# A change to a kernel

A Trainium2 kernel in raw Bass. Each change is traced through the code before it is run; then its result is given, and at the end why.

## The inputs

From the reference program:

~~~python
kernel_name = 'mk_macaron_d1_jaxref_r8_6294f9'
~~~

The reference program's inputs, by name, type and shape:

~~~text
L0_attn_u: float32 [2, 1024, 512]
L0_attn_Lambda_ri: float32 [64, 2]
L0_attn_p_ri: float32 [64, 2]
L0_attn_q_ri: float32 [64, 2]
L0_attn_Vc_ri: float32 [64, 64, 2]
L0_attn_Ct_ri: float32 [1, 64, 2]
L0_attn_Bp: float32 [64, 1]
L0_attn_D: float32 [1]
L0_attn_log_step: float32 [1]
L0_ffn_gate_q: int32 [1376, 512]
L0_ffn_gate_scale: float32 [1376]
L0_ffn_gate_A: float32 [512, 32]
L0_ffn_gate_B: float32 [32, 1376]
L0_ffn_up_q: int32 [1376, 512]
L0_ffn_up_scale: float32 [1376]
L0_ffn_up_A: float32 [512, 32]
L0_ffn_up_B: float32 [32, 1376]
L0_ffn_down_q: int32 [512, 1376]
L0_ffn_down_scale: float32 [512]
L0_ffn_down_A: float32 [1376, 32]
L0_ffn_down_B: float32 [32, 512]
~~~

## The kernel

This version passes the check below. Parts that the changes do not touch are left out, as marked.

~~~python
from contextlib import ExitStack
import concourse.bass as bass
from concourse import mybir
ALU = mybir.AluOpType
ACT = mybir.ActivationFunctionType
F32, F16, I32 = mybir.dt.float32, mybir.dt.float16, mybir.dt.int32
P = 128
Q_ZERO, Q_STEP, LR_SCALE, EPS = 7.5, 0.005, 0.02, 1e-5
Z_SCALE = 2.0 ** 11
A_SCALE = B_SCALE = 2.0 ** 8
P_SCALE = 2.0 ** 4
H_SCALE = 2.0 ** 2
CHUNKS = [(0, 2), (2, 5), (5, 8), (8, 11)]
def s4_macaron(nc, x_d, state_d, step_d, gq_d, uq_d, dq_d, scales_d, ds_d, a_d, b_d, da_d, db_d,
               omega_d, opk_d, tab_d, out_d):
    T, H = x_d.shape
    I = gq_d.shape[1]
    R = b_d.shape[0] // 4
    NS = state_d.shape[0]
    KH = H // P
    M = -(-I // P)
    LAST = I - (M - 1) * P
    SUBS = T // P
    TILES = T // 512
    TS = 4
    L = H
    rows = [P] * (M - 1) + [LAST]
    EVEN, ODD = (M + 1) // 2, M // 2
    x_v = x_d.rearrange("(s p) h -> p s h", p=P)
    out_v = out_d.rearrange("(s p) h -> p s h", p=P)
    def uses(n, m):
        return n * (EVEN if m % 2 == 0 else ODD) + m // 2
    with ExitStack() as ctx:
        def sb(name, shape, dt=F32):
            return ctx.enter_context(nc.sbuf_tensor(name, shape, dt))
        def sem(name):
            return ctx.enter_context(nc.semaphore(name))
        bank = [ctx.enter_context(nc.psum_tensor(f"bank{i}", [P, 512], F32)) for i in range(8)]
        X = sb("X", [P, SUBS, H])
        gq_raw = sb("gq_raw", [P, KH, I], I32)
        uq_raw = sb("uq_raw", [P, KH, I], I32)
        DQ = (M + 1) // 2
# ... lines 43 to 54 left out
        PT = sb("PT", [P, 2, 512], F16)
# ... lines 56 to 69 left out
        z16 = sb("z16", [P, TS, 2, H], F16)
        p_stack = sb("p_stack", [P, 2, 2, 4, R], F16)
        ident = sb("ident", [P, P])
        ident16 = sb("ident16", [P, P], F16)
        state = sb("state", [NS, 9 + 2 * NS])
        lam, pv, lv, bp, vct = (state[:, 0:2], state[:, 2:4],
# ... lines 76 to 84 left out
        vt = sb("vt", [NS, 2, 2])
        cs = sb("cs", [P, KH, 8])
        opk = sb("opk", [P, 2, KH])
        cw = sb("cw", [P, 16, KH])
        d_col = sb("d_col", [P, 1])
        ones = sb("ones", [1, P])
        k_max = sb("k_max", [1, 1])
        k_scale = sb("k_scale", [P, 3])
        work = sb("work", [P, 12, 512])
        raw_at = M - 2
        def parts(tensor, shapes, start=0):
            names = "pabc"[:len(tensor.shape)]
            flat = tensor[tuple(slice(start if i == 1 else 0, d) for i, d in enumerate(tensor.shape))]
            if len(tensor.shape) > 2:
                flat = flat.rearrange(f"{' '.join(names)} -> p ({' '.join(names[1:])})")
            flat = flat.bitcast(F32)
            pos, out = 0, []
            for n, *free in shapes:
                size = 1
                for d in free:
                    size *= d
                piece = flat[0:n, pos:pos + size]
                pos += size
                if len(free) > 1:
                    dims = "abc"[:len(free)]
                    piece = piece.rearrange(f"p ({' '.join(dims)}) -> p {' '.join(dims)}",
                                            **dict(zip(dims[1:], free[1:])))
                out.append(piece)
            return out
        tg, tu, g32, u32, silu, h32 = parts(work, [(P, 2, 512)] * 6)
        b_raw, a_raw = parts(work, [(P, 2, I), (P, KH, 2 * R)])
        da_raw, db_raw = parts(hT, [(P, M, R), (P, H)], start=raw_at)
        den, dsq, res = parts(dq_raw, [(NS, 2, L), (NS, 2, L), (NS, 2, L)])
        tab, omega_re = parts(gq_raw, [(P, 2, KH, L), (NS, 2, L)])
        phase, ptmp, toep, dtmp, dsum, czT = parts(
            uq_raw, [(P, 2, KH, P), (P, 2, P), (P, L), (P, 2, H), (P, H), (P, TS * H)])
        czs, cz16, toep16 = parts(gq_raw, [(P, 2, H), (P, TS * H), (P, L)])
        cz16 = cz16.bitcast(F16).rearrange("p (j a h) -> p j a h", j=TS, a=2)
        czT = czT.bitcast(F16).rearrange("p (j a k t) -> p j a k t", j=TS, a=2, k=KH)
        toep16 = toep16.bitcast(F16).rearrange("p (a m) -> p a m", a=2)
        s_x = [sem(f"x_sub{j}_loaded") for j in range(TS)]
        s_xrest = [sem(f"x_rest_part{c}_loaded") for c in range(2)]
        s_q = [sem(f"gate_up_chunk{c}_loaded") for c in range(len(CHUNKS))]
        s_dq = [sem(f"down_part{c}_loaded") for c in range(2)]
        s_scale_in = sem("gate_up_scales_loaded")
        s_step_in = sem("log_step_and_d_loaded")
        s_lr = sem("low_rank_a_loaded")
        s_lrb = [sem(f"low_rank_b_{g}_loaded") for g in ("gate", "up")]
        s_lrd = sem("low_rank_down_loaded")
        s_kin = sem("s4_inputs_loaded")
        s_tab = sem("tables_loaded")
        s_released = sem("transpose_released")
        s_out = sem("out_stored")
        s_const = sem("constants_ready")
# ... lines 139 to 164 left out
        class Ffn:
            def __init__(self):
                def s(what):
                    return sem(f"ffn_{what}")
                def two(what):
                    return [s(f"{what}_{b}") for b in range(2)]
                self.agg, self.var, self.rstd = s("ln_aggregated"), s("ln_var"), s("ln_rstd")
                self.zs, self.zhi, self.z16 = s("zs"), s("z_hi"), s("z16")
                self.tp0, self.xT0 = s("first_x_transposed"), s("first_xT_ready")
                self.xT = [s(f"xT_sub{j}_ready") for j in range(4)]
                self.p_mm, self.p_hi, self.p_stack = s("p_mm"), s("p_hi"), s("p_stack")
                self.p_t0, self.PT0 = s("first_p_transposed"), s("first_PT_ready")
                self.PT = two("PT_ready")
                self.pd_mm, self.pd_hi, self.pd_out = s("pd_mm"), s("pd_hi"), s("pd_ready")
                self.g_mm, self.gl_mm, self.u_mm, self.ul_mm = s("g_mm"), s("gl_mm"), s("u_mm"), s("ul_mm")
                self.tg, self.tu, self.g, self.u = two("tg"), two("tu"), two("g"), two("u")
                self.silu, self.h, self.hhi, self.hlo = two("silu"), two("h"), two("hhi"), two("hlo")
                self.d_mm, self.d_read = two("d_mm"), two("d_read")
                self.dl_mm, self.dsum, self.x_out = s("dl_mm"), s("dsum"), s("x_updated")
        f = Ffn()
        c_agg, c_var, c_rs, c_nb = (sem("conv_aggregated"), sem("conv_var"), sem("conv_rstd"),
                                    sem("conv_bias"))
        c_zs, c_zhi = sem("conv_zs"), sem("conv_z_hi")
        c_z16, c_z16_rest = sem("conv_first_z16"), sem("conv_other_z16")
        c_zT = [sem(f"conv_zT_{j}_ready") for j in range(TS)]
        c_mm = [sem(f"conv_mm_{b}") for b in range(2)]
        c_out = [sem(f"conv_out_{b}") for b in range(2)]
        LN_STEP = {TS - 1 + 2 * q: q for q in range(TS)}
        P_STEP = {2 * TS - 1 + 2 * q: q for q in range(TS)}
        def after(eng, semaphore, count):
            if not isinstance(count, int) or count > 0:
                eng.wait_ge(semaphore, count)
        def p_bank(n, j):
            return bank[4 + j % 3] if isinstance(n, int) and n == 0 else bank[1]
        def wait_z16(eng, i):
            if i < TS:
                eng.wait_ge(c_z16, i + 1)
            else:
                eng.wait_ge(c_z16_rest, i - TS + 1)
        block = ctx.enter_context(nc.Block())
        def at(s):
            return X[:, bass.ds(s, 1), :].rearrange("p a h -> p (a h)")
        @block.sync
        def _(sp):
# ... lines 209 to 212 left out
            for c, (m0, m1) in enumerate(CHUNKS):
                cols = slice(m0 * P, min(m1 * P, I))
                sp.dma_start(gq_raw[:, :, cols], gq_v[:, :, cols]).then_inc(s_q[c], 16)
                sp.dma_start(uq_raw[:, :, cols], uq_v[:, :, cols]).then_inc(s_q[c], 16)
                if c == 0:
                    for g in range(2):
# ... lines 219 to 227 left out
            sp.dma_start(opk[:, :, :], opk_d).then_inc(s_kin, 16)
            sp.dma_start(X[:, 2 * TS:SUBS, :], x_v[:, 2 * TS:SUBS, :]).then_inc(s_xrest[1], 16)
            sp.wait_ge(s_dcast, DQ)
            sp.dma_start(dq_raw[:, 0:M - 1 - DQ, :],
# ... lines 232 to 236 left out
            def transpose(n, what, j):
                cols = slice(j * P, (j + 1) * P)
                if what == "x":
                    sp.wait_ge(f.z16, n * TS + j + 1)
                    sp.sem_inc(s_released, 1)
                    sp.dma_start(xT[:, :, :, cols].rearrange("p a k t -> p (a k) t"),
                                 z16[:, j, :, :].rearrange("p a h -> p (a h)"), transpose=True)\
                        .then_inc(f.xT[j], 16)
                else:
                    sp.wait_ge(f.p_stack, n * TS + j + 1)
                    sp.sem_inc(s_released, 1)
                    sp.dma_start(PT[:, :, cols], p_stack[:, j % 2, :, :, :].rearrange("p g a r -> p (g a r)"),
                                 transpose=True).then_inc(f.PT[j % 2], 16)
            def transposes(n):
                sp.wait_ge(f.ul_mm, n * M)
                for what, j in ("x", 0), ("x", 1), ("x", 2), ("p", 0), ("x", 3), ("p", 1), ("p", 2), ("p", 3):
                    transpose(n, what, j)
            def conv_transposes(i):
                wait_z16(sp, i)
                if i >= TS:
                    sp.wait_ge(c_mm[i % 2], (i - TS) // 2 + 1)
                sp.dma_start(czT[:, i % TS, :, :, :].rearrange("p a k t -> p (a k) t"),
                             cz16[:, i % TS, :, :].rearrange("p a h -> p (a h)"), transpose=True)\
                    .then_inc(c_zT[i % TS], 16)
            with sp.Fori(1, TILES) as n:
                transposes(n)
            for i in range(TS):
                conv_transposes(i)
            for i in range(SUBS):
                if i + TS < SUBS:
                    conv_transposes(i + TS)
                if i - 1 in LN_STEP:
                    transpose(TILES, "x", LN_STEP[i - 1])
                if i in P_STEP:
                    transpose(TILES, "p", P_STEP[i])
            with sp.Fori(TILES + 1, 2 * TILES) as n:
                transposes(n)
            with sp.Fori(0, SUBS) as s:
                sp.wait_ge(f.x_out, s + (SUBS + 1))
                sp.dma_start(out_v[:, bass.ds(s, 1), :], X[:, bass.ds(s, 1), :]).then_inc(s_out, 16)
            sp.wait_ge(s_out, 16 * SUBS)
        @block.gpsimd
        def _(pool):
            pool.memset(minus_half[:, :], -0.5).then_inc(s_const, 1)
            pool.memset(ones[:, :], 1.0).then_inc(s_const, 1)
            pool.memset(ident[:, :], 0.0).then_inc(s_const, 1)
# ... lines 283 to 287 left out
            def ln_rstd(k, b):
                after(pool, f.zs, k - TS + 1)
                pool.wait_ge(f.var, k + 1)
                pool.tensor_tensor(rstd[:, b, :], veps[:, b, :], minus_half[:, 0:1], ALU.pow)\
                    .then_inc(f.rstd, 1)
            def cast_gate(c):
                cols = slice(CHUNKS[c][0] * P, min(CHUNKS[c][1] * P, I))
                pool.wait_ge(s_q[c], 32)
                pool.tensor_scalar(gw[:, :, cols], gq_raw[:, :, cols], -Q_ZERO, 1.0, ALU.add, ALU.mult)\
                    .then_inc(s_gcast, 1)
            def tile_rstds(n, subs=range(TS)):
                for j in subs:
                    ln_rstd(n * TS + j, j)
            steps = [0]
            def link(ins):
                steps[0] += 1
                ins.then_inc(s_kp, 1)
                pool.wait_ge(s_kp, steps[0])
            def s4_norms_real():
                pool.wait_ge(s_kin, 48)
                pool.wait_ge(s_exp, 1)
                pool.wait_ge(s_tab, 32)
                pool.tensor_scalar(nlam[:, :], lam, -1.0, None, ALU.mult)
                link(pool.tensor_scalar(a_step[:, 1:2], a_step[:, 0:1], 2.0, None, ALU.mult))
                link(pool.tensor_tensor(a_step[:, 2:3], nlam[:, 0:1], a_step[:, 1:2], ALU.subtract))
                pool.tensor_scalar(den[:, 0, :], omega_re[:, 0, :], a_step[:, 1:2], None, ALU.mult)
                pool.tensor_scalar(dsq[:, 0, :], omega_re[:, 1, :], nlam[:, 0:1], None, ALU.mult)
                link(pool.tensor_scalar(dsq[:, 1, :], omega_im[:, :], lam[:, 1:2], None, ALU.mult))
                link(pool.tensor_tensor(den[:, 0, :], den[:, 0, :], dsq[:, 0, :], ALU.add))
                link(pool.tensor_tensor(den[:, 0, :], den[:, 0, :], dsq[:, 1, :], ALU.add))
            def s4_norms_imag():
                pool.tensor_scalar(den[:, 1, :], omega_im[:, :], a_step[:, 2:3], None, ALU.mult)
                link(pool.tensor_scalar(dsq[:, 1, :], omega_re[:, 1, :], nlam[:, 1:2], None, ALU.mult))
                link(pool.tensor_tensor(den[:, 1, :], den[:, 1, :], dsq[:, 1, :], ALU.add))
                pool.tensor_tensor(dsq[:, 0, :], den[:, 0, :], den[:, 0, :], ALU.mult)
                link(pool.tensor_tensor(dsq[:, 1, :], den[:, 1, :], den[:, 1, :], ALU.mult))
                pool.tensor_tensor(dsq[:, 0, :], dsq[:, 0, :], dsq[:, 1, :], ALU.add).then_inc(s_den, 1)
            tile_rstds(0, range(0, 3))
            cast_gate(0)
            tile_rstds(0, range(3, TS))
            pool.wait_ge(s_lrb[1], 16)
            pool.tensor_scalar(ub_w[:, :], b_raw[:, 1, :], B_SCALE, 0.0, ALU.mult, ALU.add).then_inc(s_bhi[1], 1)
            for c in range(1, len(CHUNKS)):
                cast_gate(c)
            for m in range(M):
                if m in (0, DQ):
                    pool.wait_ge(s_dq[m // DQ], 16 if m == 0 else 32)
                pool.tensor_scalar(dw[0:rows[m], m, :], dq_raw[0:rows[m], m % DQ, :], -Q_ZERO, 1.0,
                                   ALU.add, ALU.mult).then_inc(s_dcast, 1)
            tile_rstds(1, range(0, 3))
            s4_norms_real()
# ... lines 339 to 342 left out
            def conv_rstds(c, subs):
                pool.wait_ge(c_var, subs.stop)
                pool.tensor_tensor(c_rstd[:, subs], c_veps[:, subs], minus_half[:, subs], ALU.pow)\
                    .then_inc(c_rs, 1)
                pool.wait_ge(c_rs, c + 1)
                pool.tensor_tensor(c_bias[:, subs], c_nmean[:, subs], c_rstd[:, subs], ALU.mult)\
                    .then_inc(c_nb, 1)
            def conv_low(i):
                b, j = i % 2, i % TS
                pool.wait_ge(c_zhi, i + 1)
                pool.tensor_tensor(cz16[:, j, 1, :], czs[:, b, :], cz16[:, j, 0, :], ALU.subtract)\
                    .then_inc(c_z16_rest, 1)
# ... lines 355 to 368 left out
        def _(act):
            act.dma_start(step_in[:, :], step_d.partition_broadcast(P)).then_inc(s_step_in, 16)
            act.dma_start(a_raw, a_d.rearrange("(k p) r -> p k r", p=P)).then_inc(s_lr, 16)
            act.dma_start(scales[:, :, :], scales_d).then_inc(s_scale_in, 16)
            act.wait_ge(s_step_in, 16)
            nc.scalar.activation(a_step[:, 0:1], step_in[0:NS, 0:1], ACT.Exp, scale=-1.0).then_inc(s_exp, 1)
            def p_high(n, j):
                act.wait_ge(f.p_mm, n * TS + j + 1)
                if isinstance(n, int) and n * TS + j < TS + 2:
                    after(act, f.p_t0, n * TS + j - 1)
                else:
                    act.wait_ge(f.PT[j % 2], (n - 1) * 32 + j // 2 * 16)
                for slot, part in ((0, 0), (3, 0), (2, 1)):
                    last = nc.scalar.activation(
                        p_stack[:, j % 2, :, slot, :],
                        p_bank(n, j)[:, part * 2 * R:(part + 1) * 2 * R].rearrange("p (g r) -> p g r", g=2),
                        ACT.Copy, scale=P_SCALE / (Z_SCALE * A_SCALE))
                last.then_inc(f.p_hi, 1)
            def p_out(j):
                act.wait_ge(f.p_t0, j + 1)
                nc.scalar.activation(PT[:, :, j * P:(j + 1) * P],
                                     bank[7][:, 0:P].bitcast(F16).rearrange("p (a t) -> p a t", a=2),
                                     ACT.Copy).then_inc(f.PT0, 1)
            def pd_high(n):
                act.wait_ge(f.pd_mm, n + 1)
                after(act, f.dl_mm, n * TS)
                nc.scalar.activation(PdT[:, :], bank[0][:, :], ACT.Copy,
                                     scale=1.0 / (H_SCALE * A_SCALE)).then_inc(f.pd_hi, 1)
            def x_out(j, k, bank_t):
                act.wait_ge(f.tp0, k + 1)
                nc.scalar.activation(xT[:, :, :, j * P:(j + 1) * P],
                                     bank[bank_t][:, :].bitcast(F16).rearrange("p (a k t) -> p a k t", a=2, k=KH),
                                     ACT.Copy).then_inc(f.xT0, 1)
            def scaled(out, in_, g, m):
                return nc.scalar.activation(out, in_, ACT.Copy, scale=scales[0:rows[m], g, m:m + 1])
            def h_high(n, m):
                b, r = m % 2, rows[m]
                act.wait_ge(f.h[b], uses(n, m) + 1)
                nc.scalar.activation(hT[0:r, m, 0, :], h32[0:r, b, :], ACT.Copy, scale=H_SCALE)\
                    .then_inc(f.hhi[b], 1)
            def tile(n, more, s4=False):
                for m in range(M):
                    b, r, k = m % 2, rows[m], uses(n, m)
                    act.wait_ge(f.g_mm, n * M + m + 1)
                    after(act, f.g[b], k)
                    scaled(tg[0:r, b, :], bank[0][0:r, :], 0, m).then_inc(f.tg[b], 1)
                    if m:
                        h_high(n, m - 1)
                    act.wait_ge(f.u_mm, n * M + m + 1)
                    after(act, f.u[b], k)
                    scaled(tu[0:r, b, :], bank[1][0:r, :], 1, m).then_inc(f.tu[b], 1)
                    act.wait_ge(f.g[b], k + 1)
                    after(act, f.h[b], k)
                    nc.scalar.activation(silu[0:r, b, :], g32[0:r, b, :], ACT.Silu).then_inc(f.silu[b], 1)
                    if isinstance(n, int) and n == 0 and m in (0, 2, 4):
                        cast_up(1 + m // 2)
                h_high(n, M - 1)
                pd_high(n)
                if more:
                    for j in range(TS):
                        p_high(n + 1, j)
                if s4:
                    act.wait_ge(s_toep, 1)
                    nc.scalar.activation(toep[:, :], bank[2][:, :], ACT.Copy).then_inc(s_tcopy, 1)
                    for i in range(TS):
                        conv_norm(i)
            def conv_norm(i):
                b, j = i % 2, i % TS
                act.wait_ge(c_nb, 1 + i // (SUBS - TS))
                if i >= 2:
                    wait_z16(act, i - 2)
                nc.scalar.activation(czs[:, b, :], X[:, i, :], ACT.Identity, bias=c_bias[:, i:i + 1],
                                     scale=c_rstd[:, i:i + 1]).then_inc(c_zs, 1)
                act.wait_ge(c_zs, i + 1)
                after(act, c_zT[j], i // TS * 16)
                nc.scalar.activation(cz16[:, j, 0, :], czs[:, b, :], ACT.Copy).then_inc(c_zhi, 1)
            def cast_up(c):
                act.wait_ge(s_q[c], 32)
                cols = slice(CHUNKS[c][0] * P, min(CHUNKS[c][1] * P, I))
                nc.scalar.activation(uw[:, :, cols], uq_raw[:, :, cols], ACT.Copy, bias=-Q_ZERO)\
                    .then_inc(s_ucast, 1)
            x_out(0, 0, 2)
            cast_up(0)
            x_out(1, 1, 3)
            act.wait_ge(s_lrb[0], 16)
            nc.scalar.activation(gb_w[:, :], b_raw[:, 0, :], ACT.Copy, scale=B_SCALE).then_inc(s_bhi[0], 1)
            x_out(2, 2, 2)
            p_high(0, 0)
            x_out(3, 3, 3)
            p_high(0, 1)
            p_out(0)
            p_high(0, 2)
            p_out(1)
            p_high(0, 3)
            p_out(2)
            p_out(3)
            act.wait_ge(s_scales, 1)
            act.wait_ge(s_bw, 2)
            tile(0, True)
            with act.Fori(1, TILES - 1) as n:
                tile(n, True)
            tile(TILES - 1, False, s4=True)
            for i in range(SUBS):
                if i + TS < SUBS:
                    conv_norm(i + TS)
                if i in P_STEP:
                    p_high(TILES, P_STEP[i])
            tile(TILES, True)
            with act.Fori(TILES + 1, 2 * TILES - 1) as n:
                tile(n, True)
            tile(2 * TILES - 1, False)
        @block.vector
        def _(dve):
            V = nc.vector
            def ln_stats(k, b, s):
                V.bn_stats(stats[:, :], at(s))
                dve.drain()
                V.bn_aggr(meanvar[:, b, :], stats[:, :]).then_inc(f.agg, 1)
                dve.wait_ge(f.agg, k + 1)
                V.tensor_scalar(veps[:, b, :], meanvar[:, b, 1:2], EPS, 1.0 / Z_SCALE ** 2,
                                ALU.add, ALU.mult).then_inc(f.var, 1)
            def ln_apply(n, j, s):
                b, k = j % 2, n * TS + j
                after(dve, f.z16, k - 1)
                dve.wait_ge(f.rstd, k + 1)
                V.tensor_scalar(zs[:, b, :], at(s), meanvar[:, j, 0:1], rstd[:, j, :],
                                ALU.subtract, ALU.mult).then_inc(f.zs, 1)
                dve.wait_ge(f.zs, k + 1)
                if isinstance(n, int) and n == 1:
                    dve.wait_ge(f.tp0, j + 1)
                else:
                    after(dve, f.xT[j], (n - 1) * 16)
                V.tensor_copy(z16[:, j, 0, :], zs[:, b, :]).then_inc(f.zhi, 1)
                dve.wait_ge(f.zhi, k + 1)
                V.tensor_tensor(z16[:, j, 1, :], zs[:, b, :], z16[:, j, 0, :], ALU.subtract)\
                    .then_inc(f.z16, 1)
            def p_split(n, j):
                dve.wait_ge(f.p_hi, n * TS + j + 1)
                V.scalar_tensor_tensor(p_stack[:, j % 2, :, 1, :],
                                       p_bank(n, j)[:, 0:2 * R].rearrange("p (g r) -> p g r", g=2),
                                       P_SCALE / (Z_SCALE * A_SCALE), p_stack[:, j % 2, :, 0, :],
                                       ALU.mult, ALU.subtract).then_inc(f.p_stack, 1)
            def pd_split(n):
                dve.wait_ge(f.pd_hi, n + 1)
                V.scalar_tensor_tensor(PdT[R:2 * R, :], bank[0][R:2 * R, :], 1.0 / (H_SCALE * A_SCALE),
                                       PdT[R:2 * R, :], ALU.mult, ALU.subtract).then_inc(f.pd_out, 1)
            def h_low(n, m):
                b, r = m % 2, rows[m]
                dve.wait_ge(f.hhi[b], uses(n, m) + 1)
                V.scalar_tensor_tensor(hT[0:r, m, 1, :], h32[0:r, b, :], H_SCALE, hT[0:r, m, 0, :],
                                       ALU.mult, ALU.subtract).then_inc(f.hlo[b], 1)
            def down_read(n, j):
                b, k = j % 2, n * TS + j
                dve.wait_ge(f.d_mm[b], n * 2 + j // 2 + 1)
                after(dve, f.dsum, k - 1)
                V.tensor_tensor(dtmp[:, b, :], bank[4 + b][:, :], d_scale[:, :], ALU.mult)\
                    .then_inc(f.d_read[b], 1)
            def down_add(n, j, base):
                b, k = j % 2, n * TS + j
                s = k - base * TS
                dve.wait_ge(f.dl_mm, k + 1)
                after(dve, f.x_out, k)
                dve.wait_ge(f.d_read[b], n * 2 + j // 2 + 1)
                V.scalar_tensor_tensor(dsum[:, :], bank[6][:, :], 0.5 * LR_SCALE / B_SCALE,
                                       dtmp[:, b, :], ALU.mult, ALU.add).then_inc(f.dsum, 1)
                dve.wait_ge(f.dsum, k + 1)
                V.tensor_tensor(at(s), at(s), dsum[:, :], ALU.add).then_inc(f.x_out, 1)
                if base == 0:
                    dve.drain()
# ... lines 538 to 542 left out
                    V.tensor_scalar(c_veps[:, bass.ds(s, 1)], c_meanvar[:, 1:2], EPS, 1.0 / Z_SCALE ** 2,
                                    ALU.add, ALU.mult).then_inc(c_var, 1)
            def tile(n, base, more, s4=False):
                c = LR_SCALE / (P_SCALE * B_SCALE)
                k0 = (n + 1) * TS
                x0 = k0 - base * TS
                for m in range(M):
# ... lines 550 to 553 left out
                    V.scalar_tensor_tensor(g32[0:r, b, :], bank[2][0:r, :], c, tg[0:r, b, :],
                                           ALU.mult, ALU.add).then_inc(f.g[b], 1)
                    if m:
                        h_low(n, m - 1)
# ... lines 558 to 564 left out
                    V.scalar_tensor_tensor(u32[0:r, b, :], bank[3][0:r, :], c, tu[0:r, b, :],
                                           ALU.mult, ALU.add).then_inc(f.u[b], 1)
                    dve.wait_ge(f.u[b], k + 1)
                    dve.wait_ge(f.silu[b], k + 1)
# ... lines 569 to 617 left out
            def low_rank_a():
                dve.wait_ge(s_lr, 16)
                V.tensor_scalar(a_w[:, :, 0:2 * R], a_raw, A_SCALE, None, ALU.mult).then_inc(s_ahi, 1)
                dve.wait_ge(s_ahi, 1)
                V.scalar_tensor_tensor(a_w[:, :, 2 * R:4 * R], a_raw, A_SCALE, a_w[:, :, 0:2 * R],
                                       ALU.mult, ALU.subtract).then_inc(s_aw, 1)
            def low_rank_b(g):
                w, last = (gb_w, ub_w)[g], slice(3 * R, 4 * R)
                dve.wait_ge(s_bhi[g], 1)
                V.scalar_tensor_tensor(w[last, :], b_raw[last, g, :], B_SCALE, w[last, :],
                                       ALU.mult, ALU.subtract).then_inc(s_bw, 1)
# ... lines 629 to 642 left out
            def link(ins):
                steps[0] += 1
                ins.then_inc(s_k, 1)
                dve.wait_ge(s_k, steps[0])
# ... lines 647 to 661 left out
            def s4_inverse(half):
                dve.wait_ge(s_den, 1)
                cols = slice(half * L // 2, (half + 1) * L // 2)
                V.reciprocal(dsq[:, 1, cols], dsq[:, 0, cols]).then_inc(s_inverse, 1)
            def s4_resolvents():
                dve.wait_ge(s_inverse, 2)
                V.tensor_tensor(res[:, 0, :], den[:, 0, :], dsq[:, 1, :], ALU.mult)
                V.scalar_tensor_tensor(res[:, 1, :], den[:, 1, :], -1.0, dsq[:, 1, :],
                                       ALU.mult, ALU.mult).then_inc(s_res, 1)
            def product(o, ar, ai, br, bi):
                V.tensor_tensor(cw[:, 12, :], ar, br, ALU.mult)
                V.tensor_tensor(cw[:, 13, :], ai, bi, ALU.mult)
                V.tensor_tensor(cw[:, 14, :], ar, bi, ALU.mult)
                link(V.tensor_tensor(cw[:, 15, :], ai, br, ALU.mult))
                V.tensor_tensor(cw[:, o, :], cw[:, 12, :], cw[:, 13, :], ALU.subtract)
                link(V.tensor_tensor(cw[:, o + 1, :], cw[:, 14, :], cw[:, 15, :], ALU.add))
            def s4_sums():
                dve.wait_ge(s_cauchy, 1)
                link(V.tensor_copy(cs[:, :, :], bank[5][:, 0:8 * KH].rearrange("p (k c) -> p k c", c=8)))
                product(0, cs[:, :, 1], cs[:, :, 5], cs[:, :, 2], cs[:, :, 6])
                product(2, opk[:, 0, :], opk[:, 1, :], cw[:, 0, :], cw[:, 1, :])
                product(4, opk[:, 0, :], opk[:, 1, :], cs[:, :, 3], cs[:, :, 7])
                link(V.tensor_scalar(cw[:, 4, :], cw[:, 4, :], 1.0, None, ALU.add))
            def s4_roots():
                V.tensor_tensor(cw[:, 6, :], cw[:, 4, :], cw[:, 4, :], ALU.mult)
                link(V.tensor_tensor(cw[:, 7, :], cw[:, 5, :], cw[:, 5, :], ALU.mult))
                link(V.tensor_tensor(cw[:, 6, :], cw[:, 6, :], cw[:, 7, :], ALU.add))
                link(V.reciprocal(cw[:, 7, :], cw[:, 6, :]))
                V.tensor_tensor(cw[:, 8, :], cw[:, 4, :], cw[:, 7, :], ALU.mult)
                link(V.scalar_tensor_tensor(cw[:, 9, :], cw[:, 5, :], -1.0, cw[:, 7, :],
                                            ALU.mult, ALU.mult))
                product(10, cw[:, 2, :], cw[:, 3, :], cw[:, 8, :], cw[:, 9, :])
                V.tensor_tensor(cw[:, 0, :], cs[:, :, 0], cw[:, 10, :], ALU.subtract)
                link(V.tensor_tensor(cw[:, 1, :], cs[:, :, 4], cw[:, 11, :], ALU.subtract))
                link(V.tensor_scalar(cw[:, 2:4, :], cw[:, 0:2, :], 2.0 / (L * Z_SCALE), None, ALU.mult))
            def s4_phase(k0, k1):
                dve.wait_ge(s_tab, 32)
                for k in range(k0, k1):
                    at_r, at_i = cw[:, 2, k:k + 1], cw[:, 3, k:k + 1]
                    cos, sin = tab[:, 0, k, 0:P], tab[:, 1, k, 0:P]
                    V.tensor_scalar(ptmp[:, 0, :], sin, at_i, None, ALU.mult)
                    link(V.tensor_scalar(ptmp[:, 1, :], cos, at_i, None, ALU.mult))
                    V.scalar_tensor_tensor(phase[:, 0, k, :], cos, at_r, ptmp[:, 0, :], ALU.mult, ALU.add)
                    link(V.scalar_tensor_tensor(phase[:, 1, k, :], sin, at_r, ptmp[:, 1, :],
                                                ALU.mult, ALU.subtract))
                if k1 == KH:
                    V.tensor_scalar(d_col[:, :], step_in[:, 1:2], 1.0 / Z_SCALE, None, ALU.mult)\
                        .then_inc(s_phase, 1)
            def s4_diagonal():
                dve.wait_ge(s_phase, 1)
                dve.wait_ge(s_masked, 1)
                dve.wait_ge(s_ident, 2)
                V.scalar_tensor_tensor(toep[:, 0:P], ident[:, :], d_col[:, :], toep[:, 0:P],
                                       ALU.mult, ALU.add).then_inc(s_masked, 1)
            def s4_maximum():
                dve.wait_ge(s_masked, 2)
                V.tensor_reduce(k_max[:, :], toep[0:1, :], mybir.AxisListType.X, ALU.max,
                                apply_absolute_value=True).then_inc(s_max, 1)
            def s4_split():
                dve.wait_ge(s_maxmm, 1)
                link(V.tensor_scalar(k_scale[:, 0:1], bank[3][:, 0:1], 1e-30, 2.0 ** -13, ALU.max, ALU.mult))
                link(V.reciprocal(k_scale[:, 1:2], k_scale[:, 0:1]))
                link(V.tensor_scalar(toep[:, :], toep[:, :], k_scale[:, 1:2], None, ALU.mult))
                link(V.tensor_copy(toep16[:, 0, :], toep[:, :]))
                V.tensor_tensor(toep16[:, 1, :], toep[:, :], toep16[:, 0, :], ALU.subtract).then_inc(s_split, 1)
            def conv_low(i):
                b, j = i % 2, i % TS
                dve.wait_ge(c_zhi, i + 1)
                V.tensor_tensor(cz16[:, j, 1, :], czs[:, b, :], cz16[:, j, 0, :], ALU.subtract)\
                    .then_inc(c_z16, 1)
            def conv_add(i):
                b = i % 2
                dve.wait_ge(c_mm[b], i // 2 + 1)
                V.scalar_tensor_tensor(X[:, i, :], bank[4 + b][:, :], k_scale[:, 0:1], X[:, i, :],
                                       ALU.mult, ALU.add).then_inc(c_out[b], 1)
            for j in range(TS + 1):
                if j < TS:
                    dve.wait_ge(s_x[j], 16)
                    ln_stats(j, j, j)
                if j == 0:
                    low_rank_a()
                if j:
                    ln_apply(0, j - 1, j - 1)
            p_split(0, 0)
            low_rank_b(0)
            p_split(0, 1)
            dve.wait_ge(s_scale_in, 16)
            V.tensor_scalar(scales[:, :, :], scales[:, :, :], Q_STEP / Z_SCALE, None, ALU.mult)\
                .then_inc(s_scales, 1)
            p_split(0, 2)
            p_split(0, 3)
            low_rank_b(1)
            tile(0, 0, True)
            dve.wait_ge(s_xrest[1], 16)
            with dve.Fori(1, TILES - 1) as n:
                tile(n, 0, True)
            tile(TILES - 1, 0, False, s4=True)
            for i in range(SUBS):
                if i in LN_STEP:
                    q = LN_STEP[i]
                    dve.wait_ge(c_out[q % 2], q // 2 + 1)
                    ln_stats(SUBS + q, q, q)
                conv_add(i)
                if i - 1 in LN_STEP:
                    ln_apply(TILES, LN_STEP[i - 1], LN_STEP[i - 1])
                if i in P_STEP:
                    p_split(TILES, P_STEP[i])
            for b in range(2):
                dve.wait_ge(c_out[b], SUBS // 2)
            tile(TILES, TILES, True)
            with dve.Fori(TILES + 1, 2 * TILES - 1) as n:
                tile(n, TILES, True)
            tile(2 * TILES - 1, TILES, False)
        @block.tensor
        def _(pe):
            mm = nc.tensor.matmul
            def x_transpose(j, k, bank_t):
                pe.wait_ge(f.z16, k + 1)
                after(pe, f.xT0, k - 1)
                dst = bank[bank_t][:, :].bitcast(F16).rearrange("p (a k t) -> p a k t", a=2, k=KH)
                for a in range(2):
                    for c in range(KH):
                        last = nc.tensor.transpose(dst[:, a, c, :], z16[:, j, a, c * P:(c + 1) * P],
                                                   ident16[:, :])
                last.then_inc(f.tp0, 1)
            def p_product(n, j):
                if isinstance(n, int) and n == 0:
                    pe.wait_ge(f.xT0, j + 1)
                else:
                    pe.wait_ge(f.xT[j], n * 16)
                if not (isinstance(n, int) and n == 0 and j < 3):
                    pe.wait_ge(f.p_stack, j - 2 if isinstance(n, int) and n == 0 else n * TS + j)
                for c in range(KH):
                    for a in range(2):
                        last = mm(p_bank(n, j)[:, 0:4 * R], xT[:, a, c, j * P:(j + 1) * P], a_w[:, c, :],
                                  start=(c == 0 and a == 0), stop=(c == KH - 1 and a == 1))
                last.then_inc(f.p_mm, 1)
            def p_transpose(j):
                pe.wait_ge(f.p_stack, j + 1)
                after(pe, f.PT0, j)
                for g in range(2):
                    last = nc.tensor.transpose(bank[7][:, g * P // 2:(g + 1) * P // 2].bitcast(F16),
                                               p_stack[:, j % 2, g, :, :].rearrange("p a r -> p (a r)"), ident16[:, :])
                last.then_inc(f.p_t0, 1)
            def pd_product(n, half):
                if half == 0:
# ... lines 808 to 810 left out
                for m in (range(0, DQ), range(DQ, M))[half]:
                    if m >= M - 2:
                        pe.wait_ge(f.hlo[m % 2], uses(n, m) + 1)
                    for a in range(2):
                        last = mm(bank[0][:, :], da_w[0:rows[m], m, :, :].rearrange("p a r -> p (a r)"),
                                  hT[0:rows[m], m, a, :], start=(m == 0 and a == 0),
                                  stop=(m == M - 1 and a == 1))
                if half:
                    last.then_inc(f.pd_mm, 1)
            def down_low(n, j):
                pe.wait_ge(f.pd_out, n + 1)
                after(pe, f.dsum, n * TS + j)
                mm(bank[6][:, :], PdT[:, j * P:(j + 1) * P], db_w[:, :], start=True, stop=True)\
                    .then_inc(f.dl_mm, 1)
            def down_half(n, j, half):
                b = j % 2
                if half == 0:
                    after(pe, f.d_read[b], n * 2 + j // 2)
                for m in (range(0, DQ), range(DQ, M))[half]:
                    if j == 0 and isinstance(n, int) and n == 0:
                        pe.wait_ge(s_dcast, m + 1)
                    for a in range(2):
                        last = mm(bank[4 + b][:, :], hT[0:rows[m], m, a, j * P:(j + 1) * P],
                                  dw[0:rows[m], m, :], start=(m == 0 and a == 0),
                                  stop=(m == M - 1 and a == 1))
                if half:
                    last.then_inc(f.d_mm[b], 1)
            def tile(n, more, s4=False, first=False):
                for m in range(M):
# ... lines 840 to 842 left out
                    def product(g):
                        w, dst, done = ((gw, bank[0], f.g_mm), (uw, bank[1], f.u_mm))[g]
                        after(pe, (f.tg, f.tu)[g][pb], before)
                        if m == 0 and g == 1:
                            pe.wait_ge(f.p_stack, n * TS + TS)
                        if isinstance(n, int) and n == 0:
                            pe.wait_ge((s_gcast, s_ucast)[g], 1 + sum(m >= m1 for _, m1 in CHUNKS))
                        for c in range(KH):
                            for a in range(2):
                                last = mm(dst[0:r, :], w[:, c, cols], xT[:, a, c, :],
                                          start=(c == 0 and a == 0), stop=(c == KH - 1 and a == 1))
                        last.then_inc(done, 1)
                    def low_rank(g):
                        w, dst, done = ((gb_w, bank[2], f.gl_mm), (ub_w, bank[3], f.ul_mm))[g]
                        after(pe, (f.g, f.u)[g][pb], before)
                        if m == 0 and g == 0:
                            if isinstance(n, int) and n == 0:
                                pe.wait_ge(f.PT0, TS)
                            else:
                                for b in range(2):
                                    pe.wait_ge(f.PT[b], n * 32)
                        if isinstance(n, int) and n == 0 and m == 0:
                            pe.wait_ge(s_bw, g + 1)
                        mm(dst[0:r, :], w[:, cols], PT[:, g, :], start=True, stop=True).then_inc(done, 1)
                    late = first and m == 0
                    started = late and n == 0
                    if not started:
                        product(0)
                    if not late:
                        low_rank(0)
                    if not started:
                        product(1)
                    if late:
                        low_rank(0)
                    low_rank(1)
                    if s4 and m == 2:
                        cauchy(n)
                if isinstance(n, int) and n == 0:
                    pe.wait_ge(s_dw, 1)
                    pe.wait_ge(s_kin, 48)
                    for c in range(2):
                        last = mm(bank[7][0:NS, c:c + 1], vct[:, c, :], bp, start=True, stop=True)
                    last.then_inc(s_bmm, 1)
                pd_product(n, 0)
                pd_product(n, 1)
# ... lines 888 to 909 left out
            def cauchy(n):
                pe.wait_ge(s_res, 1)
                pe.wait_ge(f.d_read[1], n * 2)
                for k in range(KH):
                    cols = slice(8 * k, 8 * k + 8)
                    mm(bank[5][:, cols], res[:, 0, k * P:(k + 1) * P], w1[:, :], start=True, stop=False)
                    last = mm(bank[5][:, cols], res[:, 1, k * P:(k + 1) * P], w2[:, :], start=False, stop=True)
                last.then_inc(s_cauchy, 1)
            def toeplitz(n):
                pe.wait_ge(s_phase, 1)
                for k in range(KH):
                    for c in range(2):
                        last = mm(bank[2][:, :], phase[:, c, k, :], tab[:, c, k, :],
                                  start=(k == 0 and c == 0), stop=(k == KH - 1 and c == 1))
                last.then_inc(s_toep, 1)
            def toeplitz_max():
                pe.wait_ge(s_const, 4)
                pe.wait_ge(s_max, 1)
                mm(bank[3][:, 0:1], ones[:, :], k_max[:, :], start=True, stop=True).then_inc(s_maxmm, 1)
            def conv_product(i):
                b, j = i % 2, i % TS
                pe.wait_ge(c_zT[j], (i // TS + 1) * 16)
                if i < 2:
                    pe.wait_ge(f.d_read[b], 2 * TILES)
                after(pe, c_out[b], i // 2)
                for c in range(KH):
                    for a, t in (0, 0), (1, 0), (0, 1):
                        last = mm(bank[4 + b][:, c * P:L], czT[:, j, a, c, :], toep16[:, t, 0:L - c * P],
                                  start=(c == 0 and a == 0 and t == 0), stop=(c == KH - 1 and t == 1))
                last.then_inc(c_mm[b], 1)
            pe.wait_ge(s_ident, 2)
            def first_products(j):
                pe.wait_ge(f.xT0, j + 1)
                cols = slice(j * P, (j + 1) * P)
                for g, w in enumerate((gw, uw)):
                    pe.wait_ge((s_gcast, s_ucast)[g], 1)
                    for c in range(KH):
                        for a in range(2):
                            last = mm(bank[g][:, cols], w[:, c, 0:P], xT[:, a, c, cols],
                                      start=(c == 0 and a == 0), stop=(c == KH - 1 and a == 1))
                    if j == TS - 1:
                        last.then_inc((f.g_mm, f.u_mm)[g], 1)
            x_transpose(0, 0, 2)
            x_transpose(1, 1, 3)
            first_products(0)
# ... lines 955 to 967 left out
            p_transpose(3)
            tile(0, True, first=True)
            with pe.Fori(1, TILES - 1) as n:
                tile(n, True)
            tile(TILES - 1, False, s4=True)
            pe.wait_ge(s_split, 1)
            for i in range(SUBS):
                conv_product(i)
                if i in P_STEP:
                    p_product(TILES, P_STEP[i])
            tile(TILES, True, first=True)
            with pe.Fori(TILES + 1, 2 * TILES - 1) as n:
                tile(n, True)
            tile(2 * TILES - 1, False)
_OUT = ((2, 1024, 512), "float32")
def kernel(**inputs):
# ... lines 984 to 988 left out
    H = a["L0_attn_u"].shape[-1]
    I = a["L0_ffn_gate_q"].shape[0]
    M = -(-I // P)
    def columns(v):
        padded = _np.zeros(M * P, v.dtype)
        padded[:I] = v
        return padded.reshape(M, P).T
# ... lines 996 to 1007 left out
    data = [
# ... lines 1009 to 1015 left out
        ("b", _np.tile(_np.stack([a["L0_ffn_gate_B"], a["L0_ffn_up_B"]], axis=1), (4, 1, 1))),
        ("down_a", down_a), ("down_b", _np.tile(a["L0_ffn_down_B"], (4, 1))),
# ... lines 1018 to 1021 left out
    for name, v in data:
        v = _np.ascontiguousarray(v)
        arrays[f"in_{name}"] = v
        args.append(nc.dram_tensor(f"in_{name}", v.shape, _mybir.dt.from_np(v.dtype), kind="ExternalInput").ap())
    shape, dtype = _OUT
    out = nc.dram_tensor("out_x", (shape[0] * shape[1], shape[2]), _mybir.dt.from_np(_np.dtype(dtype)),
# ... lines 1028 to 1032 left out
~~~

## The check

Each version is built for the chip and then run in the instruction-level simulator with its race detector on. The run must end, and the outputs must be finite and agree with the reference within bounds. A version can fail by a data race, a semaphore race, a deadlock, NaN or inf, wrong values, a read of memory that it has not written, or a refusal by the build. The simulator fills memory that was never written with NaN and refuses most reads of bytes that still belong to an earlier tile.

## Change 1, to the kernel above

~~~diff
--- before.py
+++ after.py
@@ -116,11 +116,13 @@
         da_raw, db_raw = parts(hT, [(P, M, R), (P, H)], start=raw_at)
         den, dsq, res = parts(dq_raw, [(NS, 2, L), (NS, 2, L), (NS, 2, L)])
         tab, omega_re = parts(gq_raw, [(P, 2, KH, L), (NS, 2, L)])
-        phase, ptmp, toep, dtmp, dsum, czT = parts(
+        phase, ptmp, toep, dtmp, dsum, czT_low = parts(
             uq_raw, [(P, 2, KH, P), (P, 2, P), (P, L), (P, 2, H), (P, H), (P, TS * H)])
-        czs, cz16, toep16 = parts(gq_raw, [(P, 2, H), (P, TS * H), (P, L)])
+        czs, = parts(uq_raw, [(P, 2, H)])
+        cz16, toep16, czT_high = parts(gq_raw, [(P, TS * H), (P, L), (P, TS * H)])
         cz16 = cz16.bitcast(F16).rearrange("p (j a h) -> p j a h", j=TS, a=2)
-        czT = czT.bitcast(F16).rearrange("p (j a k t) -> p j a k t", j=TS, a=2, k=KH)
+        czT = [t.bitcast(F16).rearrange("p (j a k t) -> p j a k t", j=TS, a=2, k=KH)
+               for t in (czT_low, czT_high)]
         toep16 = toep16.bitcast(F16).rearrange("p (a m) -> p a m", a=2)
         s_x = [sem(f"x_sub{j}_loaded") for j in range(TS)]
         s_xrest = [sem(f"x_rest_part{c}_loaded") for c in range(2)]
@@ -186,9 +188,11 @@
                                     sem("conv_bias"))
         c_zs, c_zhi = sem("conv_zs"), sem("conv_z_hi")
         c_z16, c_z16_rest = sem("conv_first_z16"), sem("conv_other_z16")
-        c_zT = [sem(f"conv_zT_{j}_ready") for j in range(TS)]
-        c_mm = [sem(f"conv_mm_{b}") for b in range(2)]
-        c_out = [sem(f"conv_out_{b}") for b in range(2)]
+        c_zT = [sem(f"conv_zT_pair{j}_ready") for j in range(4)]
+        c_mm = [sem(f"conv_mm_{j}") for j in range(TS)]
+        c_out = [sem(f"conv_out_{j}") for j in range(TS)]
+        c_bank = [bank[4], bank[5], bank[2], bank[3]]
+        AHEAD = TS + 2
         LN_STEP = {TS - 1 + 2 * q: q for q in range(TS)}
         P_STEP = {2 * TS - 1 + 2 * q: q for q in range(TS)}
         def after(eng, semaphore, count):
@@ -251,20 +255,21 @@
                 sp.wait_ge(f.ul_mm, n * M)
                 for what, j in ("x", 0), ("x", 1), ("x", 2), ("p", 0), ("x", 3), ("p", 1), ("p", 2), ("p", 3):
                     transpose(n, what, j)
-            def conv_transposes(i):
-                wait_z16(sp, i)
-                if i >= TS:
-                    sp.wait_ge(c_mm[i % 2], (i - TS) // 2 + 1)
-                sp.dma_start(czT[:, i % TS, :, :, :].rearrange("p a k t -> p (a k) t"),
-                             cz16[:, i % TS, :, :].rearrange("p a h -> p (a h)"), transpose=True)\
-                    .then_inc(c_zT[i % TS], 16)
+            def conv_transposes(pair):
+                wait_z16(sp, 2 * pair + 1)
+                if pair >= 4:
+                    sp.wait_ge(c_mm[(2 * pair + 1) % TS], (2 * pair - 7) // TS + 1)
+                j = 2 * pair % TS
+                sp.dma_start(czT[pair // 2 % 2][:, j:j + 2, :, :, :].rearrange("p j a k t -> p (j a k) t"),
+                             cz16[:, j:j + 2, :, :].rearrange("p j a h -> p (j a h)"), transpose=True)\
+                    .then_inc(c_zT[pair % 4], 16)
             with sp.Fori(1, TILES) as n:
                 transposes(n)
-            for i in range(TS):
-                conv_transposes(i)
+            for pair in range(AHEAD // 2):
+                conv_transposes(pair)
             for i in range(SUBS):
-                if i + TS < SUBS:
-                    conv_transposes(i + TS)
+                if i % 2 == 0 and i + AHEAD < SUBS:
+                    conv_transposes((i + AHEAD) // 2)
                 if i - 1 in LN_STEP:
                     transpose(TILES, "x", LN_STEP[i - 1])
                 if i in P_STEP:
@@ -430,7 +435,7 @@
                 if s4:
                     act.wait_ge(s_toep, 1)
                     nc.scalar.activation(toep[:, :], bank[2][:, :], ACT.Copy).then_inc(s_tcopy, 1)
-                    for i in range(TS):
+                    for i in range(AHEAD):
                         conv_norm(i)
             def conv_norm(i):
                 b, j = i % 2, i % TS
@@ -440,7 +445,9 @@
                 nc.scalar.activation(czs[:, b, :], X[:, i, :], ACT.Identity, bias=c_bias[:, i:i + 1],
                                      scale=c_rstd[:, i:i + 1]).then_inc(c_zs, 1)
                 act.wait_ge(c_zs, i + 1)
-                after(act, c_zT[j], i // TS * 16)
+                if i >= TS:
+                    pair = (i - TS) // 2
+                    act.wait_ge(c_zT[pair % 4], pair // 4 * 16 + 16)
                 nc.scalar.activation(cz16[:, j, 0, :], czs[:, b, :], ACT.Copy).then_inc(c_zhi, 1)
             def cast_up(c):
                 act.wait_ge(s_q[c], 32)
@@ -469,8 +476,8 @@
                 tile(n, True)
             tile(TILES - 1, False, s4=True)
             for i in range(SUBS):
-                if i + TS < SUBS:
-                    conv_norm(i + TS)
+                if i + AHEAD < SUBS:
+                    conv_norm(i + AHEAD)
                 if i in P_STEP:
                     p_high(TILES, P_STEP[i])
             tile(TILES, True)
@@ -730,10 +737,10 @@
                 V.tensor_tensor(cz16[:, j, 1, :], czs[:, b, :], cz16[:, j, 0, :], ALU.subtract)\
                     .then_inc(c_z16, 1)
             def conv_add(i):
-                b = i % 2
-                dve.wait_ge(c_mm[b], i // 2 + 1)
-                V.scalar_tensor_tensor(X[:, i, :], bank[4 + b][:, :], k_scale[:, 0:1], X[:, i, :],
-                                       ALU.mult, ALU.add).then_inc(c_out[b], 1)
+                j = i % TS
+                dve.wait_ge(c_mm[j], i // TS + 1)
+                V.scalar_tensor_tensor(X[:, i, :], c_bank[j][:, :], k_scale[:, 0:1], X[:, i, :],
+                                       ALU.mult, ALU.add).then_inc(c_out[j], 1)
             for j in range(TS + 1):
                 if j < TS:
                     dve.wait_ge(s_x[j], 16)
@@ -759,15 +766,15 @@
             for i in range(SUBS):
                 if i in LN_STEP:
                     q = LN_STEP[i]
-                    dve.wait_ge(c_out[q % 2], q // 2 + 1)
+                    dve.wait_ge(c_out[q], 1)
                     ln_stats(SUBS + q, q, q)
                 conv_add(i)
                 if i - 1 in LN_STEP:
                     ln_apply(TILES, LN_STEP[i - 1], LN_STEP[i - 1])
                 if i in P_STEP:
                     p_split(TILES, P_STEP[i])
-            for b in range(2):
-                dve.wait_ge(c_out[b], SUBS // 2)
+            for j in range(TS):
+                dve.wait_ge(c_out[j], SUBS // TS)
             tile(TILES, TILES, True)
             with dve.Fori(TILES + 1, 2 * TILES - 1) as n:
                 tile(n, TILES, True)
@@ -863,6 +870,9 @@
                                     pe.wait_ge(f.PT[b], n * 32)
                         if isinstance(n, int) and n == 0 and m == 0:
                             pe.wait_ge(s_bw, g + 1)
+                        if first and m == 0 and n != 0:
+                            for out_read in c_out:
+                                pe.wait_ge(out_read, SUBS // TS)
                         mm(dst[0:r, :], w[:, cols], PT[:, g, :], start=True, stop=True).then_inc(done, 1)
                     late = first and m == 0
                     started = late and n == 0
@@ -927,16 +937,17 @@
                 pe.wait_ge(s_max, 1)
                 mm(bank[3][:, 0:1], ones[:, :], k_max[:, :], start=True, stop=True).then_inc(s_maxmm, 1)
             def conv_product(i):
-                b, j = i % 2, i % TS
-                pe.wait_ge(c_zT[j], (i // TS + 1) * 16)
+                j, pair = i % TS, i // 2
+                pe.wait_ge(c_zT[pair % 4], pair // 4 * 16 + 16)
                 if i < 2:
-                    pe.wait_ge(f.d_read[b], 2 * TILES)
-                after(pe, c_out[b], i // 2)
+                    pe.wait_ge(f.d_read[i], 2 * TILES)
+                after(pe, c_out[j], i // TS)
                 for c in range(KH):
                     for a, t in (0, 0), (1, 0), (0, 1):
-                        last = mm(bank[4 + b][:, c * P:L], czT[:, j, a, c, :], toep16[:, t, 0:L - c * P],
+                        last = mm(c_bank[j][:, c * P:L], czT[pair // 2 % 2][:, j, a, c, :],
+                                  toep16[:, t, 0:L - c * P],
                                   start=(c == 0 and a == 0 and t == 0), stop=(c == KH - 1 and t == 1))
-                last.then_inc(c_mm[b], 1)
+                last.then_inc(c_mm[j], 1)
             pe.wait_ge(s_ident, 2)
             def first_products(j):
                 pe.wait_ge(f.xT0, j + 1)
~~~

### Trace

1. The hunks in order.
- Views: `czs` moves to the front of `uq_raw`. `cz16` and `toep16` move down in `gq_raw`. `czT` becomes a list of `czT_low` (old place) and `czT_high` (in `gq_raw`).
- Semaphores: `c_zT` counts by pair, `c_mm` and `c_out` grow from 2 to 4, and `c_bank` is banks 4, 5, 2, 3. `AHEAD` is 6.
- SP: one transposing DMA covers two subtiles; three pairs come before the loop, the rest on even `i`.
- ACT: `conv_norm` runs 6 ahead and waits on `c_zT` by pair.
- DVE: `conv_add`, the LN wait and the final waits use four counters.
- PE: `low_rank` gets waits on `c_out`; `conv_product` gets new banks, views and waits.

2. Sizes. `_OUT` gives T=2048 and H=512, so SUBS=16, TILES=4, KH=4. CHUNKS end at 11, so M=11 and I is at least 1281; a raw tensor holds at least 5124 floats per partition. `gq_raw` has `cz16` at 0..2048, `toep16` at 2048..2560 and `czT_high` at 2560..4608. These are disjoint and in bounds. In `uq_raw`, `czs` takes 0..1024, `phase` is exactly 0..1024, `toep` is 1280..1792 and `czT_low` starts at 3328 as before. Only `phase` is overlaid by the move.

3. Is `phase` still being read when ACT writes `czs`? Its printed reader is PE in `toeplitz`, whose last matmul increments `s_toep`. ACT does `act.wait_ge(s_toep, 1)` before the first `conv_norm`. The DVE writes of `phase` precede `s_phase`, on which `toeplitz` waits. Closed.

4. Does `cz16` or `czT_high` overwrite live table data? `tab` is 0..4096 and `omega_re` 4096..5120. DVE reads `tab` before `s_phase`, PE before `s_toep`. ACT's write follows `s_toep`, and the low halves and DMAs follow `c_zhi`. Pool's `omega_re` reads sit before `link` waits that precede `s_den`; the chain `s_den`, `s_inverse`, `s_res`, `cauchy`, `s_cauchy`, `s_phase`, `s_toep` orders them before `czT_high`. `toep16` is written after `s_maxmm`, a PE increment issued on a matmul later than `toeplitz`; the Trainium skill says matmuls start and complete in program order. No live reader remains in the printed lines.

5. The wide transpose. The source `cz16[:, j:j+2]` flattens to 2·2·512=2048 fp16 columns; the destination is [128, 16, 128] with blocks (j a k). Column ((j·2+a)·4+k)·128+p goes to partition p of block (j a k), the order `czT[...][:, j, a, c, :]` reads. Both slices are contiguous. The Trainium skill requires a 2-byte dtype, an SBUF destination, partitions in multiples of 16 and 32-byte alignment. `czT_high` starts 10240 bytes into `gq_raw`, a multiple of 32, and `gq_raw` follows `X`, which is 32768 bytes. The base itself is the allocator's. No printed limit forbids 2048 columns; the issuing queue is still SP alone, so no second transposing stream appears.

6. Are `czT` buffers reused too soon? Pair 4 (tiles 8, 9) reuses low j=0,1 from tiles 0, 1 and waits `c_mm[1]` >= 1//4+1 = 1, tile 1. Pair 5 waits `c_mm[3]` >= 1, tile 3. Pair 6 reuses the high half of tiles 4, 5 and waits `c_mm[1]` >= 5//4+1 = 2, tile 5. Pair 7 waits `c_mm[3]` >= 2, tile 7. Matmuls finish in order, so the even tile is covered.

7. Can two DMAs in flight fill one `c_zT` count? Pairs 0 and 4 share `c_zT[0]`. Pair 4 is issued after `c_mm[1]` >= 1, so PE passed its 16 waits, and after z16 of tile 9, so ACT passed `conv_norm(4)` and `conv_norm(5)`. Pair 6 follows tile 13's z16 and tile 5's product, past all waits for pair 2. Pairs 1/5 and 3/7 go likewise. The counts 16 then 32 are exact.

8. Source reuse. ACT at i=4 and 5 waits pair 0 at 16; at i=6 and 7 pair 1; at i=12 and 13 pair 4 at 32; at 15 pair 5 at 32. Each covers the old tile in slot j=i%4. For `czs[b]`, `wait_z16(act, i - 2)` remains. Pool's low write follows `c_zhi`. Closed.

9. Banks 2 and 3. ACT copies bank 2 into `toep`, and DVE reads bank 3 in `s4_split`. PE waits `s_split` before any `conv_product`; `s_split` follows the bank 3 read directly and the bank 2 copy through `toep`, its maximum and split. The masking that joins `s_tcopy` to `s_masked` is left out, but those data depend on the copy. Within the loop, tile 4 waits `c_out[0]` >= 1, tile 6 `c_out[2]` >= 1, tile 15 `c_out[3]` >= 3: always the prior reader of that bank. Tiles 0 and 1 wait `d_read[i]` >= 8, the last counts of tile 3.

10. Who protects banks 2 and 3 from tile TILES? There `first` is true, n=4, m=0, so both products go to banks 0 and 1, then `low_rank(0)` waits each `c_out` >= 4 before bank 2, and `low_rank(1)` before bank 3. DVE issues four `conv_add` per counter before its own tile, so the waits are reachable. `p_bank(4, j)` is bank 1, not one of the conv banks.

11. DVE reads. `ln_stats(SUBS + q, q, q)` reads `X[q]` after `c_out[q]` >= 1, which `conv_add(q)` gives: q=0 at i=3, q=3 at i=9, both already issued.

12. Does the new lead deadlock? SP before the loop: pair 2 needs z16 of tile 5, which needs `conv_norm(5)`, now in ACT's tile; that needs z16 of 3 and pair 0. At SP i=4 pair 5 stands before x-transpose 0 and needs tile 11's z16. ACT's `conv_norm(11)` at i=5 needs z16 of 9 and pair 3, issued at SP i=0. PE meanwhile computes tiles 4 to 7 from pairs 2 and 3, so DVE reaches `ln_stats` for q=1 and 2 with no x-transpose.

13. ACT i=7 runs `conv_norm(13)` before `p_high(4, 0)`: z16 of 11 and pair 4, both free of `p_high`. PE i=7 then needs `xT[0]` from SP i=4, reached. SP i=6 needs tile 13, already normalised before `p_high`. SP i=8 needs tile 15 from ACT i=9, before `p_high(4, 1)`; pair 7's tile 7 product precedes PE's p-product at i=7. The order closes if Pool alternates `conv_low` and `ln_rstd` at the LN steps.

14. Pool's conv loop is left out, and no printed line waits on `s_released`. A Pool wait for an x-transpose before tile 11 could close a cycle; no printed line shows one. `conv_rstds` must give `c_nb` 2 before tile 12, as before.

15. Four semaphores are added. `scalar_tensor_tensor` reading bank 2 or 3 has one PSUM tensor input, which is legal for VectorE.

16. Weighing. The riskiest new access is conv output in banks 2 and 3, closed by `pe.wait_ge(s_split, 1)` on entry and `pe.wait_ge(out_read, SUBS // TS)` on exit. The values and counts agree everywhere printed. What remains is the unseen Pool order and the wide transpose's acceptance. The forecast is a pass.

Verdict before the run: it passes the check (chance of passing: 84 in 100).

### Result

The version passed the check.

## Why change 1 passed

A near version deadlocked:

~~~text
DeadlockException: Deadlock detected!
simulate(): machine quiescent with 41 timeline(s) still parked — deadlock:
  core 0 I-1084: parked on SemWait { wait: SyncWait { sync_type: semaphore, id: 180, ant_name: Some("ffn_g_0"), wait_mode: sem_ge_imm, wait_value: Some(25), wait_reg: None }, receive_overhead_ns: 4 }
  core 0 I-2810: parked on SemWait { wait: SyncWait { sync_type: semaphore, id: 173, ant_name: Some("ffn_gl_mm"), wait_mode: sem_ge_imm, wait_value: Some(45), wait_reg: None }, receive_overhead_ns: 11 }
[cut]
~~~

From that version to this one:

~~~diff
--- before.py
+++ after.py
@@ -872,6 +872,6 @@
                             pe.wait_ge(s_bw, g + 1)
                         if first and m == 0 and n != 0:
-                            for done in c_out:
-                                pe.wait_ge(done, SUBS // TS)
+                            for out_read in c_out:
+                                pe.wait_ge(out_read, SUBS // TS)
                         mm(dst[0:r, :], w[:, cols], PT[:, g, :], start=True, stop=True).then_inc(done, 1)
                     late = first and m == 0
~~~

The new exit waits stand inside `low_rank(g)`, between the tuple assignment that binds `done` to `f.gl_mm` or `f.ul_mm` and the matmul that ends in `.then_inc(done, 1)`. The version holds because its loop uses another name: `for out_read in c_out:`. `done` therefore still names the low-rank counter.

The near version wrote `for done in c_out:`. By Python's rule the loop rebinds the local name, and after it `done` is `c_out[3]`. In tile n=4, m=0, the low-rank gate matmul would then increment `c_out[3]`. `f.gl_mm` stays at 4·11 = 44, while the message shows a wait for `ffn_gl_mm` at 45, likely the DVE's; that wait's line is left out. Until that wait passes, `g32` is not written for tile 4, so `f.g[0]` stays at 24. The message's wait for `ffn_g_0` at 25 is likely ACT's `act.wait_ge(f.g[b], k + 1)`, with `uses(4, 0)` = 24.

The waits themselves are needed and reachable. They hold banks 2 and 3 until each `c_out` reaches 4, and DVE issues four `conv_add` per counter before tile 4. On entry, `pe.wait_ge(s_split, 1)` keeps the convolution out of those banks. The rule that decides the case comes from the code, and the message confirms it. The near version on a chip: not run.

The trace in hindsight. The forecast was right. Step 10 decided the placement and reachability of the exit waits, but it looked only at order and counts. It never asked whether the loop's name leaves `done` intact for `.then_inc(done, 1)`, which is the one place where the near version broke. The recounts of steps 2, 6, 7, 8, 9, 12 and 13 agree with the code. Step 14 rested on left-out lines for Pool's order, and step 9 partly on the unseen masking. The result settles, for the simulator, that Pool's order closes no cycle and that the 2048-column transpose is accepted; it settles nothing about the chip.

To carry over. When a wait loop is inserted between the binding of a semaphore name and the `then_inc` that uses it, check that the loop variable does not rebind that name, and trace which semaphore the instruction then increments.
